# A change to a kernel

A Trainium2 kernel in raw Bass. Each change is traced through the code before it is run; then its result is given, and at the end why.

## The inputs

From the reference program:

~~~python
kernel_name = 'mk_adaln_ffn_d1_seqx_r8_5de5d0'
~~~

The reference program's inputs, by name, type and shape:

~~~text
x: float32 [32, 32, 256]
cond_2048: float32 [32, 256]
L0_cond_ada_w: float32 [256, 1536]
L0_cond_ada_b: float32 [1536]
L0_cond_qkv_w: float32 [256, 6144]
L0_cond_qkv_b: float32 [6144]
L0_cond_out_w: float32 [2048, 256]
L0_cond_out_b: float32 [256]
L0_cond_ffn_w1: float32 [256, 1024]
L0_cond_ffn_b1: float32 [1024]
L0_cond_ffn_w2: float32 [1024, 256]
L0_cond_ffn_b2: float32 [256]
L0_ffn_w1: float32 [1024, 256]
L0_ffn_g1: float32 [256]
L0_ffn_w2: float32 [1024, 256]
L0_ffn_g2: float32 [256]
L0_ffn_w3: float32 [256, 1024]
L0_ffn_g3: float32 [1024]
~~~

## The kernel

This version passes the check below. Parts that the changes do not touch are left out, as marked.

~~~python
from contextlib import ExitStack
import concourse.bass as bass
from concourse import mybir
F32 = mybir.dt.float32
F32R = mybir.dt.float32r
BF16 = mybir.dt.bfloat16
F16 = mybir.dt.float16
FP8 = mybir.dt.float8e4
ALU = mybir.AluOpType
ACT = mybir.ActivationFunctionType
AX = mybir.AxisListType
P = 128
# ... lines 13 to 23 left out
        self.sem, self.n = sem, 0
# ... lines 25 to 42 left out
def adaln_bitffn(nc, x, cond, ada_w, ada_b, qkv_w, qkv_b, out_w, out_b, ffn_w1, ffn_b1, ffn_w2, ffn_b2,
# ... lines 44 to 54 left out
    MLP = ffn_w1.shape[1]
# ... lines 56 to 59 left out
    NQ = T // QT
# ... lines 61 to 66 left out
    HALF = 2 * NQ
    NU = 2 * HALF
# ... lines 69 to 87 left out
    with ExitStack() as ctx:
        floor = Floor(nc)
        sb, at = floor.new, floor.at
        def sem(name):
            return ctx.enter_context(nc.semaphore(name))
# ... lines 93 to 134 left out
        g3_row = sb("g3_row", [P, MLP])
# ... lines 136 to 171 left out
        h_tiles = [work[:, 0:MLP], h_odd[:, :]]
# ... lines 173 to 187 left out
        hqt_bf = [(qt_bf[:, b].rearrange("p s j t -> p (s j) t"), hqt_odd[:, b]) for b in range(NQ)]
        tern = [g3_row[:, :].bitcast(F16), at("tern_odd", [P, 2 * MLP], F16, floor.where["f2_hi"])[:, :]]
# ... lines 190 to 192 left out
        late_xa = at("late_xa", [P, 2, D], F32, floor.where["w_hi0"] + 8 * MLP)
# ... lines 194 to 210 left out
        proj_banks, att_banks, wide_banks = [ctx.enter_context(nc.psum_tensor(name, [P, 2, 512], F32))
                                             for name in ("proj_banks", "att_banks", "wide_banks")]
        proj_bank, att_bank, wide_bank = [[pair[:, i, :] for i in range(2)] for pair in (proj_banks, att_banks, wide_banks)]
        out_bank, turn_bank = [ctx.enter_context(nc.psum_tensor(name, [P, 512], F32)) for name in ("out_bank", "turn_bank")]
        packed = proj_bank[0][:, 0:2 * HG * TB]
        def att_pairs(u):
            return att_banks, (proj_banks if u == NU - 1 else wide_banks)
# ... lines 218 to 223 left out
        row_rec = att_bank[1][:, 512 - 2 * HG:512]
        side = wide_bank[1]
        END_Z = [(b, t, c) for b in (NQ - 2, NQ - 1) for t in range(2) for c in range(2)]
        end_z_banks = [(proj_bank, att_bank, wide_bank)[i % 3] for i in range(len(END_Z))]
        end_ffn1_bank = (att_bank[1], att_bank[0])
        end_half_bank = ((out_bank, wide_bank[0]), proj_bank)
        end_turn_bank = wide_bank[1]
        end_last_bank = (att_bank, (wide_bank[1], turn_bank))
# ... lines 232 to 241 left out
        g_scaled = sem("g_scaled")
# ... lines 243 to 312 left out
        x2_hi_made = sem("x2_hi_made")
        x2_lo_made = sem("x2_lo_made")
        ffn1_mm = sem("ffn1_mm")
        gelu_done = sem("gelu_done")
        h_hi_made = sem("h_hi_made")
        h_lo_made = sem("h_lo_made")
        h_lo_dve = sem("h_lo_dve")
        ffn2_mm = sem("ffn2_mm")
        gb_made = sem("gb_made")
        bias_made = sem("bias_made")
        ffn2_read = sem("ffn2_read")
        xc_ready = sem("xc_ready")
        sq_ready = sem("sq_ready")
        ms_ready = sem("ms_ready")
        rms_ready = sem("rms_ready")
        q_scaled = sem("q_scaled")
        q_rounded = sem("q_rounded")
        q_rounded_act = sem("q_rounded_act")
        deq_made = sem("deq_made")
        q_turned = sem("q_turned")
        q_kept = sem("q_kept")
        z_mm = sem("z_mm")
        silu_done = sem("silu_done")
        h_ready = sem("h_ready")
        hsq_ready = sem("hsq_ready")
# ... lines 338 to 343 stand in the diff
        late_rounded = sem("late_rounded")
        hq_turned = sem("hq_turned")
        hq_kept = sem("hq_kept")
        last_mm = sem("last_mm")
        half_turned = sem("half_turned")
        half_kept = sem("half_kept")
        half_kept_dve = sem("half_kept_dve")
        table_loaded = sem("table_loaded")
        mid_scaled = sem("mid_scaled")
        mid_ready = sem("mid_ready")
        out_ready = sem("out_ready")
        out_sent = sem("out_sent")
        qkw_in = [sem(f"qkw_in{c}") for c in range(HALVES)]
        ada1_in = [sem(f"ada1_in{i}") for i in range(2)]
        x_in = [sem(f"x_in{i}") for i in range(NQ)]
        x_again = [sem(f"x_again{i}") for i in range(NQ)]
        bv_in = [sem(f"bv_in{s}") for s in range(2)]
        tern_in = [sem(f"tern_in{i}") for i in range(3)]
        block = ctx.enter_context(nc.Block())
        @block.sync
        def _(sp):
            def load_qk(g, c):
                for s in range(2):
                    c0 = s * INNER + g * GC + c * HW
                    sp.dma_start(stage[:, c * CH + s * KD * HW:c * CH + (s + 1) * KD * HW].rearrange(
# ... lines 369 to 458 left out
            sp.dma_start(g3_row[:, :], row(g3)).then_inc(g3_in, 16)
# ... lines 460 to 489 left out
        def _(pe):
# ... lines 491 to 503 left out
            def qk_unit(u, h, late=None):
                g, Q, c, r = group(u), quarter(u), h // (HG // HALVES), h % (HG // HALVES)
                hi, lo = w_hi[g % 2], w_lo[g % 2]
                if r == 0:
                    pe.wait_ge(qk_hi, HALVES * g + c + 1)
                    pe.wait_ge(qk_lo, HALVES * g + c + 1)
                if h >= 2:
                    pe.wait_ge(qk_kept, 2 * HG * u + 2 * (h - 1))
                elif u > 0 and h == 0:
                    pe.wait_ge(shifted, u)
                elif u > 0:
                    pe.wait_ge(v_kept, 2 * u)
                for s in range(2):
                    cols = [slice(c * CH + (s * KD + k) * HW + r * P, c * CH + (s * KD + k) * HW + (r + 1) * P)
                            for k in range(KD)]
                    mm = three_pass(proj_bank[h % 2][:, s * QT:(s + 1) * QT],
                                    [(hi[:, cols[k]], lo[:, cols[k]], x1_hi[:, Q, k, :], x1_lo[:, Q, k, :])
                                     for k in range(KD)], late=late if s == 0 else None)
                mm.then_inc(projected, 1)
            def opening_qk():
# ... lines 524 to 534 left out
                qk_unit(0, 1, ("rhs", (x1_lo_made, 1)))
            def first_qk_unit(u):
                Q = quarter(u)
                pe.wait_ge(x1_hi_made, Q + 1)
                qk_unit(u, 0, ("rhs", (x1_lo_made, Q + 1)))
# ... lines 540 to 561 left out
            def attend(u):
# ... lines 563 to 570 left out
                elif u == NU - 1:
                    pe.wait_ge(shifted, NU)
                    pe.wait_ge(v_kept, 2 * NU)
# ... lines 574 to 622 left out
            def x_turn(Q):
# ... lines 624 to 629 left out
                for k in range(KD):
                    for j in range(2):
                        mm = pe.transpose(turn_bank[:, k * QT + j * P:k * QT + (j + 1) * P],
                                          xn[:, j, k * P:(k + 1) * P], ident[:, :])
                mm.then_inc(x_turned, 1)
            def tern_total(p):
# ... lines 636 to 641 left out
                pe.matmul(turn_bank[:, i:i + 1], ones[:, :], abs_sum[:, i:i + 1], start=True, stop=True).then_inc(abs_total, 1)
# ... lines 643 to 655 left out
            def x2_turn(b):
                pe.wait_ge(xn2_ready, 2 * b + 2)
                if b >= 1:
                    pe.wait_ge(q_kept, 2 * b)
                for k in range(KD):
                    for j in range(2):
                        mm = pe.transpose(turn_bank[:, k * QT + j * P:k * QT + (j + 1) * P],
                                          xn2[:, j, k * P:(k + 1) * P], ident[:, :])
                mm.then_inc(x2_turned, 1)
            def end_x2_turn(b, t):
                pe.wait_ge(xn2_ready, 2 * b + t + 1)
                pe.wait_ge(at_lo_made, 2 * NU)
                for k in range(KD):
                    mm = pe.transpose(att_bank[t][:, k * P:(k + 1) * P], xn2[:, t, k * P:(k + 1) * P], ident[:, :])
# ... lines 670 to 689 left out
            def ffn2(b, t):
                if t == 0:
                    pe.wait_ge(f2_lo_made, 2)
                    pe.wait_ge(x2_scaled, b + 1)
                    if b >= 1:
                        pe.wait_ge(hq_kept, 2 * b if b == NQ - 2 else 2 * b - 1)
# ... lines 696 to 698 left out
                three_pass(turn_bank[:, t * D:(t + 1) * D],
# ... lines 700 to 703 left out
            def late_ffn2(b, t, j):
                if j == 0 and t == 0:
                    pe.wait_ge(at_lo_made, 2 * NU)
                pe.wait_ge(h_hi_made, (MT // 2) * b + j + 1)
                low = (h_lo_made, (MT // 2) * b + j + 1) if j < 2 else (h_lo_dve, j - 1)
                tok = slice(t * P, (t + 1) * P)
                last = j == MT // 2 - 1
                mm = three_pass(proj_bank[0][:, t * D:(t + 1) * D],
                                [(h_hi[:, m, tok], h_lo[:, m, tok], f2_hi[:, m, :], f2_lo[:, m, :])
                                 for m in (2 * j, 2 * j + 1)], start=(j == 0 and t == 0), stop=last and t == 1,
                                late=("lhsT", low))
                if last:
                    mm.then_inc(ffn2_mm, 1)
            def end_ffn2(b, j):
                last = MT // 2 - 1
                if j == 0:
                    pe.wait_ge(out_read, NQ)
                pe.wait_ge(h_hi_made, (MT // 2) * b + j + 1)
                for t in range(2):
                    tok = slice(t * P, (t + 1) * P)
                    mm = three_pass(out_bank[:, t * D:(t + 1) * D],
                                    [(h_hi[:, m, tok], h_lo[:, m, tok], f2_hi[:, m, :], f2_lo[:, m, :])
                                     for m in (2 * j, 2 * j + 1)], start=(j == 0 and t == 0),
                                    stop=(j == last and t == 1),
                                    late=("lhsT", (h_lo_dve, 2 + j + 1)) if t == 0 else None)
                    if j == last:
                        mm.then_inc(ffn2_mm, 1)
            def q_turn(b, t, bank=turn_bank, xg=xg, alone=False, free=False):
                if alone:
                    pe.wait_ge(q_rounded_act, 2)
                else:
# ... lines 735 to 741 stand in the diff
                    pe.wait_ge(mid_scaled, 2)
                elif t == 1 and not alone:
                    pe.wait_ge(q_kept, 2 * b + 1)
                dst = bank[:, t * D:(t + 1) * D].bitcast(F16)
                for i in range(2):
                    for k in range(KD):
                        mm = pe.transpose(dst[:, (i * KD + k) * P:(i * KD + k + 1) * P],
                                          rounded(xg[:, t, i, k * P:(k + 1) * P]), ident_h[:, :])
                mm.then_inc(q_turned, 1)
            def z_product(b, t, c, banks=wide_bank, held=None):
                if c == 0:
                    pe.wait_ge(q_kept, 2 * b + t + 1)
                if b < NQ - 2 and 2 * t + c > 0:
                    held = 4 * b + 2 * t + c
                for i in range(2):
                    if held is not None:
                        pe.wait_ge((silu_done, h_ready)[i], held)
                    for k in range(KD):
                        mm = pe.matmul(banks[i][:, :], qt_bf[:, b, t, i * KD + k, :], w12t[:, i, k, c * MC:(c + 1) * MC],
                                       start=(k == 0), stop=(k == KD - 1))
                mm.then_inc(z_mm, 1)
            def end_z(i):
                b, t, c = END_Z[i]
                earlier = [j for j in range(i) if end_z_banks[j] is end_z_banks[i]]
                held = 4 * (NQ - 2) + earlier[-1] + 1 if earlier else None
                if not earlier:
                    if end_z_banks[i] is wide_bank:
                        pe.wait_ge(gelu_done, MT * (NQ - 1))
                    elif end_z_banks[i] is att_bank:
# ... lines 771 to 774 left out
            def hq_turn(b, t, rows, bank=turn_bank):
                pe.wait_ge(hq_rounded, 2 * b + t + 1)
                if t == 0:
                    pe.wait_ge(x2_scaled, b + 2)
                    pe.wait_ge(q_kept, 2 * b + 2)
                elif bank is turn_bank:
                    pe.wait_ge(hq_kept, 2 * b + 1)
                else:
                    pe.wait_ge(at_lo_made, 2 * (HALF + 2 * b + 5))
                for m in range(MT):
                    mm = pe.transpose(bank[:, :].bitcast(F16)[:, m * P:(m + 1) * P], rounded(rows[:, m * P:(m + 1) * P]),
                                      ident_h[:, :])
                mm.then_inc(hq_turned, 1)
            def last_product(b, t, dst, cols, rows):
                pe.wait_ge(hq_kept, 2 * b + t + 1)
# ... lines 790 to 792 left out
            def last_of_pair(a, b, t):
                pe.wait_ge(gelu_done, MT * b + 6)
                last_product(a, t, wide_bank[0], slice(t * D, (t + 1) * D), hqt_bf[a][t])
            def keep_running(n, bank=att_bank[1], of=ident[:, :]):
# ... lines 797 to 809 left out
            pe.transpose(att_bank[0][:, 0:NBIAS], bias_rows, ident[0:NBIAS, 0:NBIAS]).then_inc(turned0, 1)
# ... lines 811 to 814 left out
            for u in range(HALF):
                if u > 0 and u % 2 == 0:
                    first_qk_unit(u)
                elif u > 0:
                    qk_unit(u, 0)
                if u > 0:
                    qk_unit(u, 1)
                if u in (2, 4):
                    x_turn(u // 2 + 1)
                qk_unit(u, 2)
                if u >= 1:
                    attend(u - 1)
                qk_unit(u, HG - 1)
                v_unit(u, 0)
                v_unit(u, 1)
                if u == 0:
                    ada_cols(side, 3 * D, [ada2_in, ada2_in], range(2 * KD))
                if u in (2, 4, 5):
                    tern_total((2, 4, 5).index(u))
                score(u)
                if u == 0:
                    x_turn(1)
                    gates()
                else:
                    for t in range(2):
                        out_proj(u - 1, t)
                if u in TERN_UNITS:
# ... lines 842 to 848 stand in the diff
                qk_unit(u, 3)
                v_unit(u, 0)
                if a >= 0:
                    q_turn(a, 0)
                v_unit(u, 1)
                if a < 0:
                    score(u)
                out_proj(u - 1, 0)
                if a >= 0:
                    pe.wait_ge(at_lo_made, 2 * u)
                    z_product(a, 0, 0)
                    q_turn(a, 1)
                    score(u)
                out_proj(u - 1, 1)
                if a >= 0:
                    z_product(a, 0, 1)
                u = u + 1
                qk_unit(u, 0)
                if a >= 0:
                    z_product(a, 1, 0)
                qk_unit(u, 1)
                if a >= 0:
                    z_product(a, 1, 1)
                qk_unit(u, 2)
                if b >= 0:
                    x2_turn(b)
                qk_unit(u, 3)
                v_unit(u, 0)
                attend(u - 1)
                v_unit(u, 1)
                score(u)
                out_proj(u - 1, 0)
                if u < NU - 1:
                    if b >= 0:
                        pe.wait_ge(at_lo_made, 2 * u)
                        ffn1(b, range(MT // 2))
                    out_proj(u - 1, 1)
                    if b >= 0:
                        ffn1(b, [MT // 2])
                    if a >= 0:
                        hq_turn(a, 0, h_tiles[0])
                    if b >= 0:
                        ffn1(b, range(MT // 2 + 1, MT))
# ... lines 892 to 897 stand in the diff
                        last_of_pair(a, b, 1)
                    if b >= 0:
                        ffn2(b, 1)
            a, b = NQ - 2, NQ - 1
            out_proj(NU - 2, 1)
            pe.wait_ge(at_lo_made, 2 * (NU - 1))
            ffn1(a, range(0, 2))
            attend(NU - 1)
            ffn1(a, range(2, 5))
            for t in range(2):
                out_proj(NU - 1, t)
# ... lines 909 to 923 stand in the diff
            end_ffn2(b, 1)
# ... lines 925 to 934 stand in the diff
            pe.wait_ge(h_ready, 4 * a + 2)
            keep_running(8)
            q_turn(b, 0, out_bank)
            q_turn(b, 1, turn_bank, alone=True)
            end_z(4)
            end_z(5)
            end_z(6)
            end_z(7)
            for n in (2, 3, 4):
                keep_running(4, turn_bank)
                pe.wait_ge(h_ready, 4 * b + n)
            half_cols = (hqt_bf[b][0], late_hqt[1])
            def end_last(t):
                pe.wait_ge(h_ready, 4 * b + 4)
                last_product(a, t, end_last_bank[0][t], slice(0, D), (late_hqt[0], hqt_bf[a][0])[t])
            def end_hq_turn(t, bank):
                pe.wait_ge(late_rounded, t + 1)
                pe.wait_ge(h_ready, 4 * b + 2)
                for m in range(MT):
                    mm = pe.transpose(bank[:, :].bitcast(F16)[:, m * P:(m + 1) * P],
                                      rounded(late_hw[t][:, m * P:(m + 1) * P]), ident_h[:, :])
                mm.then_inc(hq_turned, 1)
            def half_turn(t, i):
                pe.wait_ge(hq_rounded, 2 * (NQ - 2) + 2 * t + i + 1)
                pe.wait_ge(q_kept, 2 * NQ)
# ... lines 960 to 965 left out
            def half_product(t, i):
# ... lines 967 to 970 left out
                if i == 0:
                    pe.wait_ge(hq_kept, 2 * b)
# ... lines 973 to 977 left out
            end_hq_turn(0, turn_bank)
# ... lines 979 to 991 left out
        def _(dve):
# ... lines 993 to 996 left out
            def ffn_after(n):
                dve.wait_ge(ffn_steps, n)
# ... lines 999 to 1022 left out
            def x1_make(Q):
                dve.wait_ge(x_turned, Q + 1)
                dve.wait_ge(x1_lo_made, Q)
                turned = turn_bank[:, :].rearrange("p (k t) -> p k t", k=KD)
                s4 = turn_bank[:, :].rearrange("p (k b t) -> p k b t", k=KD, b=QB)
# ... lines 1028 to 1050 left out
            def opening_x():
# ... lines 1052 to 1055 left out
                s4 = turn_bank[:, :].rearrange("p (k b t) -> p k b t", k=KD, b=QB)
# ... lines 1057 to 1076 left out
            def tern_thresholds(p):
# ... lines 1078 to 1080 left out
                dve.tensor_scalar(mean, turn_bank[:, i:i + 1], 1.0 / (MLP * D), None, ALU.mult).then_inc(abs_read, 1)
# ... lines 1082 to 1102 left out
            def keep_v(u, t):
                dve.wait_ge(projected, NPROJ * u + HG + t + 1)
                dve.wait_ge(bv_in[u % 2], 16 * (1 + u // HALF))
                if u > 0:
                    dve.wait_ge(attended, 2 * u - 1 + t)
                else:
                    dve.wait_ge(cols_made, 2)
                dve.tensor_tensor(v_sb[:, t, :], proj_bank[t][:, :], bv_row[:, u % 2, :], ALU.add).then_inc(v_kept, 1)
# ... lines 1111 to 1119 left out
            def softmax_norm(u):
                sc = scores[:, :, :]
                dve.wait_ge(exp_done, u + 1)
                dve.tensor_reduce(row_sum[:, :], sc, AX.X, ALU.add).then_inc(sum_ready, 1)
                dve.wait_ge(sum_ready, u + 1)
                dve.reciprocal(row_rec, row_sum[:, :]).then_inc(rec_ready, 1)
                dve.wait_ge(rec_ready, u + 1)
                dve.tensor_tensor(sc, sc, row_rec.unsqueeze(2).broadcast_to([P, 2 * HG, TB]),
                                  ALU.mult).then_inc(normed, 1)
                dve.wait_ge(normed, u + 1)
                dve.transpose(probs_t[:, :, :], sc).then_inc(probs_turned, 1)
            def at_turn(u, p):
                dve.wait_ge(attended, 2 * u + 2)
                dve.transpose(att_from(u, p), attended_rows(u, p)).then_inc(at_turned, 1)
            def at_low(u, p):
                dve.wait_ge(at_hi_made, 2 * u + p + 1)
                dve.tensor_tensor(att_to(at_lo, p), att_from(u, p), att_to(at_hi, p).bitcast(F32),
                                  ALU.subtract).then_inc(at_lo_made, 1)
            def attention_tail(u):
                if u > 0:
                    for p in range(2):
                        at_turn(u - 1, p)
                    keep_v(u, 0)
                    for p in range(2):
                        at_low(u - 1, p)
                    if u == 6:
                        split_qk(2, 0)
                    keep_v(u, 1)
            def residual(b, xa=xa):
                dve.wait_ge(gate1_in, 16 * BPT * (NQ + b + 1))
                dve.wait_ge(out_mm, 2 * (HALF + 2 * b + 2))
                if xa is not late_xa:
# ... lines 1152 to 1158 left out
            def residual_stats(b, xa=xa):
                dve.wait_ge(res_done, b + 1)
                stats = [steps.up(dve.bn_stats(bn2[:, t, :], xa[:, t, :])) for t in range(2)]
                for t in range(2):
                    ffn_after(stats[t])
                    dve.bn_aggr(mv2[:, t, :], bn2[:, t, :]).then_inc(var2_ready, 1)
            def x2_norm(b, xa=xa):
                dve.wait_ge(rstd2_ready, b + 1)
                for t in range(2):
                    dve.tensor_scalar(xn2[:, t, :], xa[:, t, :], mv2[:, t, 0:1], rstd2[:, t:t + 1], ALU.subtract,
                                      ALU.mult).then_inc(xn2_ready, 1)
            def x2_scale(b):
                dve.wait_ge(x2_turned, b + 1)
                d4 = x2.rearrange("p k (b t) -> p k b t", b=QB)
                s4 = turn_bank[:, :].rearrange("p (k b t) -> p k b t", k=KD, b=QB)
# ... lines 1174 to 1180 left out
            def end_x2_scale(b):
                d4 = [late_x2[:, :, t * P:(t + 1) * P].rearrange("p k (b t) -> p k b t", b=BPT) for t in range(2)]
                for t in range(2):
                    dve.wait_ge(x2_turned, b + t + 1)
                    s4 = att_bank[t][:, 0:KD * P].rearrange("p (k b t) -> p k b t", k=KD, b=BPT)
# ... lines 1186 to 1195 left out
            def ffn_residual(b, bank=turn_bank, xa=xa, gate=gate2):
# ... lines 1197 to 1208 left out
            def quantise_round(b, t, maxima, xg=xg):
                ffn_after(maxima)
                n = steps.up(dve.reciprocal(qrec[:, t, :], amax[:, t, :]))
                dve.wait_ge(rms_ready, 2 * b + t + 1)
                ffn_after(n)
                n = steps.up(dve.tensor_scalar(qscale[:, t, :], qrec[:, t, :], 127.0, rms[:, t:t + 1], ALU.mult, ALU.min))
                ffn_after(n)
# ... lines 1216 to 1218 left out
            def quantise_deq(b, t):
                n = steps.up(dve.tensor_scalar(qmax[:, t, :], amax[:, t, :], rms[:, t:t + 1], 127.0, ALU.mult, ALU.max))
                dve.wait_ge(ln_done, 1)
                ffn_after(n)
                dve.scalar_tensor_tensor(deq[:, b % 2, t, :], qmax[:, t, :], 0.5 / 127.0 / QUANT_CAP, alpha[:, 0:2], ALU.mult,
                                         ALU.mult).then_inc(deq_made, 1)
            def end_quantise(b, xa, xg, first, between):
# ... lines 1226 to 1228 left out
                ffn_after(n)
# ... lines 1230 to 1232 left out
                ffn_after(n)
# ... lines 1234 to 1237 left out
                ffn_after(n)
# ... lines 1239 to 1249 left out
                ffn_after(n)
# ... lines 1251 to 1258 left out
            def last_add(b):
                dve.wait_ge(ffn2_read, b + 1)
                dve.tensor_tensor(late_xa[:, :, :], late_xa[:, :, :], gb, ALU.add).then_inc(xc_ready, 1)
            def last_weigh(b):
                dve.wait_ge(xc_ready, b + 1)
                return steps.up(dve.tensor_tensor(xg, late_xa[:, :, :].unsqueeze(2).broadcast_to([P, 2, 2, D]),
                                                  g12_row[:, :, :].unsqueeze(1).broadcast_to([P, 2, 2, D]), ALU.mult))
            def last_amax(n):
                ffn_after(n)
# ... lines 1268 to 1270 left out
            def last_inverse(n):
                ffn_after(n)
                return steps.up(dve.reciprocal(qrec[:, :, :], amax[:, :, :]))
            def last_scale(b, n):
                dve.wait_ge(rms_ready, 2 * b + 2)
                ffn_after(n)
# ... lines 1277 to 1287 left out
            def last_deq(b, n):
                dve.wait_ge(ln_done, 2)
                ffn_after(n)
# ... lines 1291 to 1299 left out
            def inverse_of(b, t, maximum):
                ffn_after(maximum)
                return steps.up(dve.reciprocal(hqrec[:, b % 2, t:t + 1], hamax[:, b % 2, t:t + 1]))
            def scale_of(b, t, inverse):
                dve.wait_ge(hrms_ready, 2 * b + t + 1)
                ffn_after(inverse)
                dve.tensor_scalar(hqscale[:, b % 2, t:t + 1], hqrec[:, b % 2, t:t + 1], 127.0, hrms[:, b % 2, t:t + 1],
                                  ALU.mult, ALU.min).then_inc(hq_scaled, 1)
            def hidden(b, t, c, banks=wide_bank, h=h_tiles):
                cols = slice(c * MC, (c + 1) * MC)
                dve.wait_ge(deq_made, 2 * b + t + 1)
                dve.wait_ge(silu_done, 4 * b + 2 * t + c + 1)
                dve.scalar_tensor_tensor(h[t][:, cols], banks[1][:, :], deq[:, b % 2, t, 1:2], swish[:, cols],
                                         ALU.mult, ALU.mult).then_inc(h_ready, 1)
            def weigh(h, g, dst):
                return steps.up(dve.tensor_tensor(dst, h, g, ALU.mult))
            def hidden_max(b, t, h):
                return steps.up(dve.tensor_reduce(hamax[:, b % 2, t:t + 1], h, AX.X, ALU.max, apply_absolute_value=True))
            def hidden_scales(b, t, maximum):
                ffn_after(maximum)
                n = steps.up(dve.reciprocal(hqrec[:, b % 2, t:t + 1], hamax[:, b % 2, t:t + 1]))
                dve.wait_ge(hrms_ready, 2 * b + t + 1)
                ffn_after(n)
                return dve.tensor_scalar(hqscale[:, b % 2, t:t + 1], hqrec[:, b % 2, t:t + 1], 127.0, hrms[:, b % 2, t:t + 1], ALU.mult, ALU.min)
            def hidden_deq(b, t):
                n = steps.up(dve.tensor_scalar(hqmax[:, b % 2, t:t + 1], hamax[:, b % 2, t:t + 1], hrms[:, b % 2, t:t + 1], 127.0, ALU.mult,
                                               ALU.max))
# ... lines 1327 to 1335 stand in the diff
                hidden_deq(b, t)
            def output(b, t, src):
                tile = xin[:, 2 * b + t, :]
                dve.wait_ge(x_again[b], 16)
                dve.wait_ge(hdeq_made, 2 * b + t + 1)
                dve.scalar_tensor_tensor(tile, src, hdeq[:, b % 2, t:t + 1], tile, ALU.mult, ALU.add).then_inc(out_ready, 1)
            def outputs(b, bank=wide_bank[0]):
                dve.wait_ge(last_mm, 2 * b + 2)
                for t in range(2):
                    output(b, t, bank[:, t * D:(t + 1) * D])
            x_stats(0)
            x_norm(0)
            dve.wait_ge(cols_made, 2)
            opening_x()
            for u in range(HALF):
                if u == 0:
                    x_stats(1)
                    x_norm(1)
                    for t in range(2):
                        keep_v(0, t)
                    ada_part(1, 3, side, True)
                    ada_part(1, 3, side, False)
                    softmax_shift(0)
                    dve.wait_ge(gate_mm, 1)
                    dve.wait_ge(gate_bias_in, 32)
                    dve.tensor_tensor(gate_rows, side[0:NB, :], gate_bias, ALU.add).then_inc(gate_rows_made, 1)
                else:
                    if u == 2:
                        x_norm(2)
                    softmax_norm(u - 1)
# ... lines 1366 to 1395 left out
            softmax_norm(HALF - 1)
            for q in range(NQ):
                u, b, a = HALF + 2 * q, q - 1, q - 2
                if a >= 0:
                    ffn_residual(a)
                    dve.wait_ge(g_scaled, 2)
                    weighed = [quantise_weigh(a, t) for t in range(2)]
                for p in range(2):
                    at_turn(u - 1, p)
                if a >= 0:
                    ffn_after(weighed[0])
                    quantise_round(a, 0, quantise_amax(0))
                    ffn_after(weighed[1])
# ... lines 1409 to 1411 left out
                if a < 0:
                    keep_v(u, 0)
                for p in range(2):
                    at_low(u - 1, p)
                if a >= 0:
                    quantise_round(a, 1, maxima)
                    for t in range(2):
                        quantise_deq(a, t)
                    keep_v(u, 0)
                keep_v(u, 1)
                if a >= 0:
                    hidden(a, 0, 0)
                softmax_shift(u)
                if b >= 0:
                    residual(b)
                if a >= 0:
                    hidden(a, 0, 1)
                if b >= 0:
                    residual_stats(b)
                if a >= 0:
                    hidden(a, 1, 0)
                u = u + 1
                if b >= 0:
                    x2_norm(b)
                if a >= 0:
                    hidden(a, 1, 1)
# ... lines 1438 to 1474 stand in the diff
                m = slice(2 * j, 2 * j + 2)
                dve.wait_ge(h_hi_made, (MT // 2) * b + j + 1)
# ... lines 1477 to 1490 stand in the diff
                ffn_after(inverse)
                dve.tensor_scalar(hqscale[:, b % 2, t:t + 1], hqrec[:, b % 2, t:t + 1], 127.0, hrms[:, b % 2, t:t + 1],
                                  ALU.mult, ALU.min).then_inc(hq_scaled, 1)
            def round_last(t):
                dve.wait_ge(hq_scaled, 2 + t + 1)
                for i in range(2):
                    dve.tensor_scalar(late_weighted[:, t, half[i]], late_weighted[:, t, half[i]], hqscale[:, b % 2, t:t + 1],
                                      ROUND, ALU.mult, ALU.add).then_inc(hq_rounded, 1)
            end_hidden(0, late_h)
            end_hidden(1, late_h)
            last_gate(b)
            last_add(b)
            weighed = last_weigh(b)
            maxima = last_amax(weighed)
            inverse = last_inverse(maxima)
            last_scale(b, inverse)
            last_round(b)
            product = last_product(b)
            last_deq(b, product)
            end_hidden(2, late_h)
            end_hidden(3, late_h)
            dve.wait_ge(h_weighted, 2)
            maximum0 = hidden_max(a, 0, late_hw[0])
            inverse0 = inverse_of(a, 0, maximum0)
            scale_of(a, 0, inverse0)
            end_hidden(4, h_tiles)
            end_hidden(5, h_tiles)
            dve.wait_ge(h_weighted, 4)
            maximum1 = hidden_max(a, 1, late_hw[1])
            end_hidden(6, h_tiles)
            end_hidden(7, h_tiles)
# ... lines 1522 to 1524 left out
            weighed = weigh(h_tiles[1][:, half[1]], g3_row[:, half[1]], late_weighted[:, 1, half[1]])
            dve.wait_ge(h_weighted, 6)
            last_maximum0 = hidden_max(b, 0, late_weighted[:, 0, :])
# ... lines 1528 to 1531 left out
            ffn_after(weighed)
            last_maximum1 = hidden_max(b, 1, late_weighted[:, 1, :])
# ... lines 1534 to 1538 left out
            ffn_after(n)
# ... lines 1540 to 1547 left out
        def _(act):
# ... lines 1549 to 1631 left out
            def square(b, t, xa=xa, others=None):
# ... lines 1633 to 1635 left out
                if b > 0:
                    act.wait_ge(hsq_ready, others or 2 * b)
                act.activation(dump[:, 0:D], xa[:, t, :], ACT.Square, accum_out=sq_sum[:, t:t + 1]).then_inc(sq_ready, 1)
            def scale_rows():
                act.wait_ge(rows_in, 16 * 4)
                act.activation(g12_row[:, :, :], g12_row[:, :, :], ACT.Copy, scale=QUANT_CAP).then_inc(g_scaled, 1)
                act.wait_ge(g3_in, 16)
                act.activation(g3_row[:, :], g3_row[:, :], ACT.Copy, scale=QUANT_CAP).then_inc(g_scaled, 1)
            def keep_q(b, t, bank=turn_bank):
                act.wait_ge(q_turned, 2 * b + t + 1)
                act.activation(qt_bf[:, b, t, :, :], bank[:, t * D:(t + 1) * D].bitcast(F16).rearrange(
                    "p (j t) -> p j t", j=2 * KD), ACT.Copy, bias=-ROWS).then_inc(q_kept, 1)
# ... lines 1648 to 1664 left out
            def square_hidden(b, t, h=None, others=None):
                act.wait_ge(h_ready, 4 * b + 2 * t + 2)
                act.wait_ge(sq_ready, others or 2 * b + 2)
                if 2 * b + t > 0:
                    act.wait_ge(hsq_ready, 2 * b + t)
                if b > 1:
                    act.wait_ge(hms_ready, 2 * (b - 2) + t + 1)
                act.activation(dump, (h or h_tiles)[t], ACT.Square, accum_out=hsq_sum[:, b % 2, t:t + 1]).then_inc(hsq_ready, 1)
            def keep_hq(b, t, dst, bank=turn_bank):
                act.wait_ge(hq_turned, 2 * b + t + 1)
                act.activation(dst, bank[:, :].bitcast(F16).rearrange("p (m t) -> p m t", m=MT), ACT.Copy,
                               bias=-ROWS).then_inc(hq_kept, 1)
# ... lines 1677 to 1681 left out
            act.copy(bias_cols[:, :], att_bank[0][:, 0:NBIAS]).then_inc(cols_made, 1)
# ... lines 1683 to 1723 left out
            for q in range(NQ):
# ... lines 1725 to 1758 left out
                    high_wo(3)
                if b >= 0:
                    x2_high(b)
                for p in range(2):
                    at_high(u - 1, p)
                if a >= 0:
                    square_hidden(a, 1)
                exponent(u)
                if b < 0:
                    high_f2()
                    scale_rows()
                else:
                    load_table(ACT.Gelu)
                    gelu(b, 0)
                    h_high(b, 0)
                    if u == NU - 1:
                        for p in range(2):
                            at_high(u, p)
                    gelu(b, 1)
                    h_high(b, 1)
                    if 0 <= a and u < NU - 1:
                        keep_hq(a, 0, hqt_bf[a][0])
                    gelu(b, 2)
                    h_high(b, 2)
                    if u == NU - 1:
# ... lines 1784 to 1791 stand in the diff
            gelu(b, 1, end_ffn1_bank)
            h_high(b, 0)
            square(a, 1)
            gelu(b, 2, end_ffn1_bank)
            h_high(b, 1)
            gelu(b, 3, end_ffn1_bank)
            h_high(b, 2)
            keep_q(a, 0)
            h_high(b, 3)
            def late_round(t):
                act.wait_ge(hq_scaled, t + 1)
                act.activation(late_hw[t], late_hw[t], ACT.Identity, scale=hqscale[:, a % 2, t:t + 1],
                               bias=round_col[:, :]).then_inc(late_rounded, 1)
            def keep_half(t, i):
                act.wait_ge(half_turned, 2 * t + i + 1)
                act.activation((hqt_bf[b][0], late_hqt[1])[t][:, i * MT // 2:(i + 1) * MT // 2, :],
                               end_half_bank[t][i][:, 0:D].bitcast(F16).rearrange("p (m t) -> p m t", m=MT // 2), ACT.Copy,
                               bias=-ROWS).then_inc(half_kept, 1)
            def round_tile():
                act.wait_ge(q_scaled, 2)
                for i in range(2):
                    act.activation(xg[:, 1, i, :], xg[:, 1, i, :], ACT.Identity, scale=qscale[:, 1, i:i + 1],
                                   bias=round_col[:, :]).then_inc(q_rounded_act, 1)
            load_table(ACT.Silu)
# ... lines 1816 to 1821 stand in the diff
            square(b, 1, late_xa, 5)
            end_silu(3)
            for t in range(2):
                act.wait_ge(last_mm, 2 * a)
                act.wait_ge(hdeq_made, 2 * (a - 1) + t + 1)
                act.wait_ge(bias_made, NQ)
                act.activation(late_gb[:, t, :], turn_bank[:, t * D:(t + 1) * D], ACT.Copy,
                               scale=hdeq[:, (a - 1) % 2, t:t + 1]).then_inc(mid_scaled, 1)
            round_tile()
            keep_q(b, 0, out_bank)
            keep_q(b, 1, turn_bank)
            end_silu(4)
            end_silu(5)
            end_silu(6)
            square_hidden(a, 1, late_h, 8)
            end_silu(7)
            square_hidden(b, 0, None, 8)
            late_round(0)
            square_hidden(b, 1, None, 8)
            late_round(1)
            keep_hq(a, 0, late_hqt[0][:, :, :])
            keep_hq(a, 1, hqt_bf[a][0], end_turn_bank)
            keep_half(0, 0)
            keep_half(0, 1)
            keep_half(1, 0)
        @block.gpsimd
        def _(pool):
# ... lines 1849 to 1910 left out
                pool.tensor_tensor(xa[:, :, :], xa[:, :, :], gb, ALU.add).then_inc(bias_made, 1)
            def h_low(b, j):
                m = slice(2 * j, 2 * j + 2)
                pool.wait_ge(h_hi_made, (MT // 2) * b + j + 1)
                pool.tensor_tensor(h_lo[:, m, :], hf(2 * j, 2), h_hi[:, m, :].bitcast(F32), ALU.subtract).then_inc(h_lo_made, 1)
            def rms_of(b, t):
                if b > 0:
                    pool.wait_ge(deq_made, 2 * b + t - 1)
                pool.wait_ge(sq_ready, 2 * b + t + 1)
                pool.tensor_scalar(mean_sq[:, t:t + 1], sq_sum[:, t:t + 1], 1.0 / D, RMS_EPS, ALU.mult,
                                   ALU.add).then_inc(ms_ready, 1)
                pool.wait_ge(ms_ready, 2 * b + t + 1)
                inv_sqrt(rms[:, t:t + 1], mean_sq[:, t:t + 1], rms_ready)
            def rms_of_both(b):
                pool.wait_ge(deq_made, 2 * b)
                pool.wait_ge(sq_ready, 2 * b + 2)
                pool.tensor_scalar(mean_sq[:, :], sq_sum[:, :], 1.0 / D, RMS_EPS, ALU.mult, ALU.add).then_inc(ms_ready, 2)
                pool.wait_ge(ms_ready, 2 * b + 2)
                pool.tensor_tensor(rms[:, :], mean_sq[:, :], minus_half[:, :], ALU.pow).then_inc(rms_ready, 2)
            def hidden_rms(b, t):
                if b > 1:
                    pool.wait_ge(hdeq_made, 2 * (b - 2) + t + 1)
                pool.wait_ge(hsq_ready, 2 * b + t + 1)
                pool.tensor_scalar(hmean_sq[:, b % 2, t:t + 1], hsq_sum[:, b % 2, t:t + 1], 1.0 / MLP, RMS_EPS, ALU.mult,
# ... lines 1935 to 1940 stand in the diff
            x_rstd(1)
            low_half(1, 0)
            low_half(1, 1)
            low_v(1)
            low_wo(0)
            x_rstd(2)
            x_rstd(3)
            low_wo(1)
            accumulate(0)
            accumulate(1)
            low_f1()
            low_half(2, 0)
            low_half(2, 1)
            accumulate(2)
            low_v(2)
            low_half(3, 0)
            low_half(3, 1)
            low_wo(2)
            low_v(3)
            accumulate(3)
            low_wo(3)
            low_f2()
            for q in range(1, NQ):
                b, a = q - 1, q - 2
                if a >= 0:
                    for t in range(2):
                        rms_of(a, t)
                gate_bias(b)
                x2_rstd(b)
                ffn_bias(b)
# ... lines 1971 to 1976 stand in the diff
            def end_weigh(i, dst, h):
                q, t, c = END_Z[i]
                cols = slice(c * MC, (c + 1) * MC)
                pool.wait_ge(h_ready, 4 * (NQ - 2) + i + 1)
                pool.tensor_tensor(dst[:, cols], h[:, cols], g3_row[:, cols], ALU.mult).then_inc(h_weighted, 1)
            x2_rstd(b)
            rms_of(a, 0)
            rms_of(a, 1)
            pool.wait_ge(h_lo_dve, 6)
            gate_bias(b, gate1, late_gb)
            ffn_bias(b, late_xa, late_gb)
            pool.wait_ge(g_scaled, 2)
            end_weigh(0, late_hw[0], late_h[0])
            end_weigh(1, late_hw[0], late_h[0])
            rms_of_both(b)
            hidden_rms(a, 0)
            pool.wait_ge(deq_made, 2 * NQ)
            end_weigh(2, late_hw[1], late_h[1])
            end_weigh(3, late_hw[1], late_h[1])
            pool.wait_ge(x_again[a - 1], 16)
            pool.wait_ge(mid_scaled, 2)
            pool.tensor_tensor(xin[:, 2 * (a - 1):2 * a, :], xin[:, 2 * (a - 1):2 * a, :], late_gb, ALU.add).then_inc(mid_ready, 1)
            end_weigh(4, late_weighted[:, 0], h_tiles[0])
            hidden_rms(a, 1)
            end_weigh(5, late_weighted[:, 0], h_tiles[0])
            hidden_rms(b, 0)
            end_weigh(6, late_weighted[:, 1], h_tiles[1])
# ... lines 2004 to 2023 left out
~~~

## The check

Each version is built for the chip and then run in the instruction-level simulator with its race detector on. The run must end, and the outputs must be finite and agree with the reference within bounds. A version can fail by a data race, a semaphore race, a deadlock, NaN or inf, wrong values, a read of memory that it has not written, or a refusal by the build. The simulator fills memory that was never written with NaN and refuses most reads of bytes that still belong to an earlier tile.

## Change 1, to the kernel above

~~~diff
--- before.py
+++ after.py
@@ -338,6 +338,7 @@
         hms_ready = sem("hms_ready")
         hrms_ready = sem("hrms_ready")
         h_weighted = sem("h_weighted")
+        g_weighed = sem("g_weighed")
         hq_scaled = sem("hq_scaled")
         hq_rounded = sem("hq_rounded")
         hdeq_made = sem("hdeq_made")
@@ -735,7 +736,7 @@
                     pe.wait_ge(q_rounded, 2 * (2 * b + t + 1))
                 pe.wait_ge(ffn2_read, b + 1)
                 if b == NQ - 2 and t == 0:
-                    pe.wait_ge(hq_kept, 2 * b)
+                    pe.wait_ge(hq_kept, 2 * b - 1)
                 if t == 1 and free:
                     pe.wait_ge(gelu_done, MT * (NQ - 1))
                 elif alone:
@@ -842,7 +843,8 @@
                     tern_turn(TERN_UNITS.index(u))
             for q in range(NQ):
                 u, b, a = HALF + 2 * q, q - 1, q - 2
-                qk_unit(u, 0)
+                if q != 2:
+                    qk_unit(u, 0)
                 qk_unit(u, 1)
                 attend(u - 1)
                 qk_unit(u, 2)
@@ -892,6 +894,8 @@
                     if a >= 0:
                         last_of_pair(a, b, 0)
                         hq_turn(a, 1, h_tiles[1], att_bank[0])
+                    if q == 1:
+                        qk_unit(u + 1, 0)
                     if b >= 0:
                         ffn2(b, 0)
                     if a >= 0:
@@ -909,15 +913,14 @@
             ffn1(a, range(5, 6))
             hq_turn(a - 1, 0, h_tiles[0])
             ffn1(a, range(6, MT))
-            for j in range(3):
-                late_ffn2(a, 0, j)
-            hq_turn(a - 1, 1, h_tiles[1])
+            for t in range(2):
+                for j in range(2):
+                    late_ffn2(a, t, j)
             for t in range(2):
                 end_x2_turn(b, t)
-            for j in range(3):
-                late_ffn2(a, 1, j)
-            for t in range(2):
-                late_ffn2(a, t, 3)
+            for j in (2, 3):
+                for t in range(2):
+                    late_ffn2(a, t, j)
             ffn1(b, range(MT), end_ffn1_bank, True)
             end_ffn2(b, 0)
             q_turn(a, 0, turn_bank, late_xg)
@@ -925,10 +928,13 @@
             q_turn(a, 1, wide_bank[1], late_xg, free=True)
             end_z(0)
             end_z(1)
+            pe.wait_ge(q_kept, 2 * a + 1)
+            hq_turn(a - 1, 1, h_tiles[1])
             end_ffn2(b, 2)
             end_ffn2(b, 3)
             end_z(2)
             end_z(3)
+            pe.wait_ge(hq_kept, 2 * a)
             for t in range(2):
                 last_product(a - 1, t, turn_bank, slice(t * D, (t + 1) * D), hqt_bf[a - 1][t])
             pe.wait_ge(xc_ready, NQ)
@@ -1327,9 +1333,6 @@
                 ffn_after(n)
                 dve.tensor_scalar(hdeq[:, b % 2, t:t + 1], hqmax[:, b % 2, t:t + 1], 0.5 / 127.0 / QUANT_CAP, alpha[:, 2:3], ALU.mult,
                                   ALU.mult).then_inc(hdeq_made, 1)
-            def hidden_weigh(b, t):
-                dve.wait_ge(hsq_ready, 2 * b + t + 1)
-                return weigh(h_tiles[t], g3_row[:, :], h_tiles[t])
             def hidden_round(b, t, maximum):
                 ffn_after(steps.up(hidden_scales(b, t, maximum)))
                 dve.tensor_scalar(h_tiles[t], h_tiles[t], hqscale[:, b % 2, t:t + 1], ROUND, ALU.mult, ALU.add).then_inc(hq_rounded, 1)
@@ -1438,37 +1441,30 @@
                 softmax_norm(u - 1)
                 if b >= 0:
                     x2_scale(b)
-                if a >= 0:
-                    weighed = hidden_weigh(a, 0)
+                keep_v(u, 0)
+                for p in range(2):
+                    at_turn(u - 1, p)
+                for p in range(2):
+                    at_low(u - 1, p)
                 if b >= 0:
                     x2_low(b, b + 1)
-                for p in range(2):
-                    at_turn(u - 1, p)
-                keep_v(u, 0)
-                for p in range(2):
-                    at_low(u - 1, p)
                 keep_v(u, 1)
                 softmax_shift(u)
                 if u == NU - 1:
                     softmax_norm(u)
-                if a >= 0:
-                    ffn_after(weighed)
-                    maximum = hidden_max(a, 0, h_tiles[0])
                 if u == NU - 1:
                     for p in range(2):
                         at_turn(u, p)
-                else:
-                    softmax_norm(u)
-                if a >= 0:
-                    hidden_round(a, 0, maximum)
-                if u == NU - 1:
                     for p in range(2):
                         at_low(u, p)
                 if a >= 0:
-                    weighed = hidden_weigh(a, 1)
-                    ffn_after(weighed)
-                    hidden_round(a, 1, hidden_max(a, 1, h_tiles[1]))
-                    if u < NU - 1:
+                    dve.wait_ge(g_weighed, 2 * a + 1)
+                    hidden_round(a, 0, hidden_max(a, 0, h_tiles[0]))
+                if u < NU - 1:
+                    softmax_norm(u)
+                    if a >= 0:
+                        dve.wait_ge(g_weighed, 2 * a + 2)
+                        hidden_round(a, 1, hidden_max(a, 1, h_tiles[1]))
                         outputs(a)
             a, b = NQ - 2, NQ - 1
             def h_low(b, j):
@@ -1477,14 +1473,16 @@
                 dve.tensor_tensor(h_lo[:, m, :], hf(2 * j, 2), h_hi[:, m, :].bitcast(F32), ALU.subtract).then_inc(h_lo_dve, 1)
             residual(b, late_xa)
             residual_stats(b, late_xa)
+            x2_norm(b, late_xa)
             h_low(a, 2)
-            x2_norm(b, late_xa)
             h_low(a, 3)
             end_x2_scale(b)
             ffn_residual(a, proj_bank[0])
             end_quantise(a, xa, late_xg[:, :, :, :], lambda: h_low(b, 0), lambda: h_low(b, 1))
             for j in range(2, MT // 2):
                 h_low(b, j)
+            dve.wait_ge(g_weighed, 2 * a)
+            hidden_round(a - 1, 1, hidden_max(a - 1, 1, h_tiles[1]))
             half = [slice(i * MC, (i + 1) * MC) for i in range(2)]
             def scale_last(t, inverse):
                 dve.wait_ge(hrms_ready, 2 * b + t + 1)
@@ -1784,8 +1782,8 @@
                         keep_hq(a, 0, hqt_bf[a][0])
                     gelu(b, 3)
                     h_high(b, 3)
-                    if 0 <= a:
-                        keep_hq(a, 1, hqt_bf[a][1], att_bank[0] if u < NU - 1 else turn_bank)
+                    if 0 <= a and u < NU - 1:
+                        keep_hq(a, 1, hqt_bf[a][1], att_bank[0])
             a, b = NQ - 2, NQ - 1
             gelu(b, 0, end_ffn1_bank)
             square(a, 0)
@@ -1816,6 +1814,7 @@
             keep_q(a, 1, wide_bank[1])
             end_silu(0)
             end_silu(1)
+            keep_hq(a - 1, 1, hqt_bf[a - 1][1])
             square_hidden(a, 0, late_h, 6)
             end_silu(2)
             square(b, 0, late_xa, 5)
@@ -1935,6 +1934,10 @@
                                    ALU.add).then_inc(hms_ready, 1)
                 pool.wait_ge(hms_ready, 2 * b + t + 1)
                 inv_sqrt(hrms[:, b % 2, t:t + 1], hmean_sq[:, b % 2, t:t + 1], hrms_ready)
+            def hidden_weigh(b, t):
+                pool.wait_ge(g_scaled, 2)
+                pool.wait_ge(hsq_ready, 2 * b + t + 1)
+                pool.tensor_tensor(h_tiles[t], h_tiles[t], g3_row[:, :], ALU.mult).then_inc(g_weighed, 1)
             x_rstd(0)
             pool.wait_ge(qk_lo, HALVES)
             low_v(0)
@@ -1971,6 +1974,7 @@
                 if a >= 0:
                     for t in range(2):
                         hidden_rms(a, t)
+                        hidden_weigh(a, t)
                 for j in range(MT // 2 if b < NQ - 2 else 2):
                     h_low(b, j)
             a, b = NQ - 2, NQ - 1
~~~

### Trace

1. Hunks, in order.
- New semaphore `g_weighed`.
- `q_turn`: `hq_kept` wait for b=2, t=0 drops from 4 to 3 (`turn_bank`).
- PE loop: `qk_unit(12, 0)` (`proj_bank[0]`) leaves the head of q=2 and goes before `ffn2(0, 0)` in q=1.
- PE tail: `late_ffn2` is reordered (`proj_bank[0]`), and `hq_turn(1, 1)` moves after `end_z(1)` with a `q_kept` 5 wait. `hq_kept` 4 is awaited before `last_product(1, t)`.
- DVE: `hidden_weigh` is removed, the odd-unit order changes, `x2_norm(3)` moves before `h_low(2, 2)`, and `hidden_round(1, 1)` moves after `h_low(3, 3)`.
- ACT: `keep_hq(1, 1)` moves after `end_silu(1)`.
- Pool: new `hidden_weigh`, multiplying `h_tiles[t]` by `g3_row` in place.

2. Constants. `x_turn` for u in (2, 4) gives quarters 2 and 3, and `x_rstd` reaches 3, so NQ=4, HALF=8, NU=16. `ffn1` and `h_high` give MT=8. In the tail a=2, b=3.

3. `qk_unit(12, 0)`. In q=1, u is 11 at the insertion, so the call is for 12, and `q != 2` skips exactly that call later. Is `proj_bank[0]` free? The h=0 branch waits `shifted` 12, which `softmax_shift(11)` gives after reading `packed`; PE issued `score(11)` earlier. Calls until `qk_unit(12, 1)` are `ffn2(0, 0)` and `ffn2(0, 1)`, in `turn_bank`. The `projected` increments keep their sequence, because `v_unit(11, 1)` is already issued. `shifted` 12 needs nothing from ffn2, so no cycle appears.

4. Pool weighing. Who else touches `h_tiles[t]`? `hidden(b, t, c)` writes it and ACT's `square_hidden` reads it after `h_ready` 4b+2t+2, then raises `hsq_ready` to 2b+t+1, which the new helper awaits. `g3_row` is scaled by ACT and `g_scaled` 2 is awaited. Both operands are SBUF, so no PSUM rule for GpSimd is touched; `end_weigh` has the same form. Counts: (0,0)=1, (0,1)=2, (1,0)=3, (1,1)=4. DVE waits 1, 2 in q=2, 3 in q=3, and `2*a`=4 in the tail. All match.

5. The removed DVE `hidden_weigh` took its `hsq_ready` wait with it. The ordering now runs ACT, Pool, DVE through `g_weighed`. `ffn_after(weighed)` is replaced by the same wait, since the multiply is no longer on DVE. `hidden_max` feeds `hidden_scales` through `ffn_after(maximum)`.

6. Could Pool starve DVE? `hidden_weigh(a, 0)` follows `hidden_rms(a, 0)`, on whose `hrms_ready` the rounding already depends. `hidden_weigh(a, 1)` needs `square_hidden(a, 1)`, which ACT issues before `gelu(b, 0)`. The following Pool `h_low` calls therefore cannot block it. No cycle.

7. DVE odd unit, `keep_v(u, 0)` now ahead of `at_turn(u-1, p)`. Formerly `at_turn` had already awaited `attended` 2u; now only `attended, 2*u - 1 + t` = 2u-1 binds. Does 2u-1 free `v_sb[:, 0, :]`? The wait is written per t, which suits one increment per token tile of `attend`; the body of `attend` is left out, so this remains a residual risk. The read of `proj_bank[0]` is behind `projected`, and attend writes `att_banks` and `wide_banks` for u-1 below 15. PE issues `v_unit(u, 0)` before `attend(u - 1)`, so DVE does not block it.

8. `softmax_norm(13)` now follows `hidden_round(0, 0)`. It writes `row_rec` in `att_bank[1]`. `hq_turn(0, 1)` writes `att_bank[0]`, another bank, and also needs `hq_rounded` 2, raised after that norm on DVE. The norm needs `exp_done` 14, behind `score(13)` and so behind `attend(12)`. `x2_low` after `at_low` delays only ffn1.

9. `late_ffn2`. Order is (t0 j0, t0 j1, t1 j0, t1 j1), turns, (t0 j2, t1 j2, t0 j3, t1 j3). `start` is true only at j=0, t=0. The Trainium skill's PSUM page says the first flag clears the whole bank's bits, later writes overwrite where the bit is clear and add where set, so columns 256 to 511 begin correctly at t1 j0. `stop` is at j=3, t=1, which is last. Low-part waits: `h_lo_made` 9 and 10, `h_lo_dve` 1 and 2.

10. Do the interposed `end_x2_turn` calls block? They need `xn2_ready` from `x2_norm(3)`, now before `h_low(2, 2)` on DVE. Had it stayed later it would still not depend on PE's j=2. `x2_norm(3)` needs `x2_rstd(3)` on Pool, behind `hidden_weigh(1, 1)` and `h_low(2, 0..1)`, which need `h_hi_made` 9 and 10 only. ACT reaches those through ffn1(2), issued earlier. Progress holds.

11. `turn_bank` in the tail.
- `hq_turn(1, 0)` is read by `keep_hq(1, 0)`, `hq_kept` 3. `q_turn(2, 0)` awaits 3: `2 * b - 1`.
- `keep_q(2, 0)` reads it, raising `q_kept` 5. The added wait `q_kept, 2 * a + 1` is 5, and `q_turn(2, 1)` went to `wide_bank[1]`. So `hq_turn(1, 1)` may overwrite the whole bank; its own wait is `hq_kept` 3.
- `keep_hq(1, 1)` raises 4, and PE waits `2 * a`=4 before `last_product(1, 0)` writes there. `last_product` alone would wait 3 for t=0, so the new line closes this.

12. Cycle test in the tail. `hq_turn(1, 1)` needs `hq_rounded` 4, from DVE after `h_low(3, 3)`, which needs `h_hi_made` 16. ACT's `h_high(3, 3)` follows `keep_q(2, 0)`, fed by `q_turn(2, 0)`, which PE issued earlier. ACT's `keep_hq(1, 1)` sits after `end_silu(1)`, fed by `end_z(1)`, also earlier on PE. DVE's `hidden_round(1, 1)` precedes `end_hidden(0)`, and ACT's `end_silu(2)` comes after the keep. Nothing loops.

13. Later reuse. `end_hidden(6, h_tiles)` overwrites `h_tiles[1]`: it needs `silu_done` for `end_z(6)`, issued after PE's `hq_kept` 4 wait, hence after the transposes read. `hdeq_made` reaches 4 before ACT's mid loop uses it, and `hq_rounded` and `hdeq_made` keep their increment order. `hidden_rms(3, t)` awaits `hdeq_made` 3 and 4, so `hrms[:, 1, :]` is not overwritten early.

14. Left out are the addresses of `h_odd`, `hqt_odd`, `late_xg` and `late_h`. An alias with `late_xg`, written by `end_quantise` before the postponed round, cannot be judged here. One extra semaphore shows no sign of exceeding the 256 on the core, of which some are reserved.

15. Weighing. No printed line shows a fault. The riskiest new access is the delayed full-bank write of `turn_bank` by `hq_turn(1, 1)`, closed by `pe.wait_ge(q_kept, 2 * a + 1)` before it and `pe.wait_ge(hq_kept, 2 * a)` after. Remaining risks are the hidden aliases and the `attended` granularity in step 7. The forecast is that the version passes.

Verdict before the run: it passes the check (chance of passing: 80 in 100).

### Result

The version passed the check. It also gave the right result on a Trainium2 chip.

## Why change 1 passed

A near version failed with a data race:

~~~text
PsumBankConflict: PSUM bank conflict (core 0): PE WRITE(turn_bank) and the earlier Activation READ(turn_bank) both use PSUM bank 7, partitions 0-31, and nothing orders them: the earlier instruction is Activation instruction #305 and engine PE is only synchronized with Activation instructions through #303.
Prior Instruction I-5632 : ACT Activation wait:S[hq_turned]>=4 out=[dt.bfloat16@hqt_odd_127_set+1024:[[4096, 128], [1, 1024]]] in=[dt.float16@turn_bank_set:[[1024, 128], [1, 1024]], -1536, 1, 0] func=ActivationFunctionType.Copy  update:S[hq_kept]++1
[cut]
~~~

From that version to this one:

~~~diff
--- before.py
+++ after.py
@@ -935,4 +935,5 @@
             end_z(2)
             end_z(3)
+            pe.wait_ge(hq_kept, 2 * a)
             for t in range(2):
                 last_product(a - 1, t, turn_bank, slice(t * D, (t + 1) * D), hqt_bf[a - 1][t])
~~~

The riskiest spot is `turn_bank` in the tail. ACT's `keep_hq(a - 1, 1, ...)` now reads the whole bank after `end_silu(1)`, and PE's `last_product(1, 0)` overwrites its first half soon after. `last_product` itself waits only `hq_kept, 2 * b + t + 1`, which is 3 for t=0. `keep_hq(1, 0)` already gives 3, so it does not cover the second reader. The added `pe.wait_ge(hq_kept, 2 * a)` asks for 4, the increment of `keep_hq(1, 1)`.

The near version lacks only that line. Its message names an Activation read of `turn_bank` with `wait:S[hq_turned]>=4`, output `hqt_odd` and `update:S[hq_kept]++1`: that is `keep_hq(1, 1)`. PE was synchronized through Activation #303, while the read is #305. The PE write is likely `last_product(1, 0)`; the message does not print that instruction.

The deciding rule is the message's: two engines using one PSUM bank on the same partitions must be ordered. The PSUM skill page gives it per bank and quadrant, as a hardware error on the chip. At the other end, `pe.wait_ge(q_kept, 2 * a + 1)` holds `hq_turn(1, 1)` until `keep_q(2, 0)` has read the bank. `z_product` waits for the same `q_kept` count of 5 at b=2, t=0, c=0, so if `end_z(0)` calls it, in lines left out, the added wait repeats one that PE has already passed. Dropping that wait was not run.

The trace in hindsight. The forecast was right. Step 11 decided it: it set the built-in wait of 3 for t=0 against the needed 4 and named the added line as what closes the gap, which the near run confirms. Step 14 left open the addresses of `h_odd`, `hqt_odd`, `late_xg` and `late_h`, step 7 rested on the left-out body of `attend`, and step 3 on the unprinted `softmax_shift`. The pass shows the checker found no fault there, and the chip run gave right values.

To carry over. When a PSUM read is moved later on its engine, recount the next writer's semaphore wait to that bank for its first iteration: a wait indexed by t may cover only the earlier reader.
